# A change to a kernel

A Trainium2 kernel in raw Bass. Each change is traced through the code before it is run; then its result is given, and at the end why.

## The inputs

From the reference program:

~~~python
kernel_name = 'mk_gnn_preln_d2_gnn_r32_a3cde5'
~~~

The reference program's inputs, by name, type and shape:

~~~text
x: float32 [3125, 128]
src: int32 [100000]
dst: int32 [100000]
edge_weight: float32 [100000]
L0_gnn_ln1_g: float32 [128]
L0_gnn_ln1_b: float32 [128]
L0_gnn_W_head: float32 [128, 128]
L0_gnn_W_tail: float32 [128, 128]
L0_gnn_W_ent: float32 [128, 128]
L0_gnn_attn: float32 [1, 8, 16]
L0_gnn_ln2_g: float32 [128]
L0_gnn_ln2_b: float32 [128]
L0_gnn_W_ff1: float32 [512, 128]
L0_gnn_b_ff1: float32 [512]
L0_gnn_W_ff2: float32 [128, 512]
L0_gnn_b_ff2: float32 [128]
L1_gnn_W0: float32 [128, 128]
L1_gnn_b0: float32 [128]
L1_gnn_W1: float32 [128, 128]
L1_gnn_b1: float32 [128]
L1_gnn_W2: float32 [128, 128]
L1_gnn_b2: float32 [128]
~~~

## The kernel

This version passes the check below. Parts that the changes do not touch are left out, as marked.

~~~python
from contextlib import ExitStack
import concourse.bass as bass
from concourse import mybir
F32 = mybir.dt.float32
BF16 = mybir.dt.bfloat16
I32 = mybir.dt.int32
ALU = mybir.AluOpType
ACT = mybir.ActivationFunctionType
AX = mybir.AxisListType
P = 128
N_NODES = 3125
N_EDGES = 100000
F = 128
BN = 125
NB = N_NODES // BN
HEADS, HD = 8, 16
D_FF = 4 * F
FFC = D_FF // P
HOPS, ALPHA, SLOPE, EPS = 5, 0.15, 0.2, 1e-5
LAYERS = 3
TILES = -(-N_EDGES // P)
CHUNKS = 16
ITEM_COUNT = N_EDGES // P + NB
G = 4
SLOTS = 4
PER_ITER = G * SLOTS
ITEMS = -(-ITEM_COUNT // PER_ITER) * PER_ITER
ITERS = ITEMS // PER_ITER
GROUPS = ITERS * SLOTS
CI = ITEMS // CHUNKS
L = CI * P
GB = -(-GROUPS // P)
KB = -(-ITEMS // P)
BANK = 512
# ... lines 35 to 40 stand in the diff
AHEAD = SLOTS - 1
TABLES = HOPS - 1
WN = 5
WINDOWS = N_NODES // WN
# ... lines 45 to 56 left out
RING = 5
# ... lines 58 to 63 left out
ROUND = 1.5 * 2.0 ** 23
# ... lines 65 to 76 left out
def bank_buckets(k):
    return k * BPB, min(NB, (k + 1) * BPB)
PARTS = ((0, (BANKS + 1) // 2), ((BANKS + 1) // 2, BANKS))
def part_buckets(part):
    return part[0] * BPB, min(NB, part[1] * BPB)
def gnn_stack(nc, a, out):
    ctx = ExitStack()
    with ctx:
        def sb(name, shape, dt=F32):
            return ctx.enter_context(nc.sbuf_tensor(name, shape, dt))
        def sem(name):
# ... lines 88 to 96 stand in the diff
        packed = [dram(f"packed{k}", (TILES * P, 4)) for k in range(SORT_PASSES)]
        item_bucket_d = dram("item_bucket_d", (KB * P,), I32)
        item_key_d = dram("item_key_d", (CHUNKS, KB * P // CHUNKS, P))
        adj = dram("adj", (P, WINDOWS + WIN_SPARE, ROW))
        win_d = dram("win_d", (WIN_ITEMS,))
        cols_d = dram("cols_d", (P, 3 * WIN_ITEMS))
        dinv_d = dram("dinv_d", (N_NODES,))
# ... lines 104 to 107 left out
        h0 = sb("h0", [P, NB, F])
# ... lines 109 to 112 left out
        ex_it = sb("ex_it", [P, ITEMS, HEADS])
# ... lines 114 to 122 left out
        w_raw = raw[:, 0:3 * F].rearrange("p (k f) -> p k f", f=F)
        w_qkv = sb("w_qkv", [P, 3 * F])
        ff1_raw = raw[:, 3 * F:3 * F + D_FF].rearrange("p (c f) -> p c f", f=F)
        ff1_t = sb("ff1_t", [P, D_FF])
        ff2_raw = raw[:, 3 * F + D_FF:3 * F + 2 * D_FF]
        ff2_t = sb("ff2_t", [P, FFC, F])
        w_gcn = sb("w_gcn", [P, LAYERS, F])
        b_ff1 = sb("b_ff1", [P, FFC])
        rowvec = sb("rowvec", [P, 6, F])
        G1, B1, G2, B2, BFF2, ATTN = range(6)
        b_gcn = sb("b_gcn", [P, LAYERS])
# ... lines 134 to 157 left out
        U = sb("U", [P, 3 * L])
# ... lines 159 to 161 left out
        KEY_MAIN = L - P
        key = U[:, 0:KEY_MAIN]
        key_last = sb("key_last", [P, P])
        at = [0]
# ... lines 166 to 170 left out
        x_sb, na, nb_pad = node
        nb_ = nb_pad[:, 0:NB]
# ... lines 173 to 176 left out
        ga_wide = ga_flat.rearrange("p (s g f) -> p s g f", s=SLOTS, g=G)
# ... lines 178 to 183 left out
        dloc_b = hT[:, BN * G // 2:BN * G // 2 + KB * P // 2].bitcast(BF16)
        item_deg = ex_it[:].rearrange("p i h -> p (i h)")[:, 0:GB * BN * G].rearrange("p (k n g) -> p k n g", k=GB, g=G)
        dst_all = ga_flat[:, 0:TILES].bitcast(I32)
        dst_next = hT[:, TILES:2 * TILES].bitcast(I32)
        dst_allf = hT[:, 0:TILES]
        dst_allw = hT[:, 2 * TILES:3 * TILES]
        row_all = U[:, 0:3 * KB * P].bitcast(I32).rearrange("p (k n) -> p k n", k=KB)
# ... lines 191 to 196 stand in the diff
            n = shape[0] if len(shape) == 1 else shape[0] * shape[1]
            sort_at[0] += n
            assert sort_at[0] <= 2 * NB * F
            v = U[:, sort_at[0] - n:sort_at[0]]
            return v if len(shape) == 1 else v.rearrange("p (t c) -> p t c", c=shape[1])
        edges = sort_part(TILES, 4)
        s_raw = sort_part(TILES)
        s_digit = sort_part(TILES)
# ... lines 205 to 250 left out
        win_out = sem("win_out")
# ... lines 252 to 271 left out
        consts_in = sem("consts_in")
        dst_in = sem("dst_in")
        x_in = sem("x_in")
        masks_set = sem("masks_set")
# ... lines 276 to 280 left out
        rows_ready = sem("rows_ready")
# ... lines 282 to 286 left out
        key_out = sem("key_out")
        key_in = sem("key_in")
# ... lines 289 to 303 left out
        edges_copied = sem("edges_copied")
# ... lines 305 to 319 left out
        got_first = [sem(f"got_first{k}") for k in range(SLOTS)]
# ... lines 321 to 326 stand in the diff
        gcn_done = sem("gcn_done")
        msgs_ready = sem("msgs_ready")
        groups_done = sem("groups_done")
        step_link = sem("step_link")
# ... lines 331 to 339 left out
        table_out = sem("table_out")
# ... lines 341 to 357 left out
        x_again = sem("x_again")
# ... lines 359 to 373 left out
        def cut(*at):
            return list(zip(at[:-1], at[1:]))
        def msgs_before(s):
            return GROUPS + 1 + 2 * s * GROUPS
        def item_of(r, k, ahead=0):
            return r * PER_ITER + (k + ahead) * G
# ... lines 380 to 383 left out
        WIN_COUNT_AT, WIN_GATHER_AT, WIN_ROWS_AT, WIN_TURN_AT, WIN_OUT_AT = 8, 14, 22, 26, 31
        KEY_LOAD_AT, KEY_AT, KEY_AT2 = 33, 38, 40
        KEY_PER_ITER = CHUNKS // 4
        WHY_BOUNDED = "a count of the NB bounds at or below the item"
        WHY_WINDOWS = "a window or a spare row after them"
        def buckets_of(pe, i):
            _, b = nc.values_load_multi_w_load_instructions(bucket_row[0:1, bass.ds(i, G)], engines=(pe.engine,),
# ... lines 391 to 396 left out
        def turned_rows(v):
# ... lines 398 to 403 stand in the diff
        def _(sp):
            in_rows = {n: a[n][0:TILES * P].rearrange("(p t) -> p t", p=P) for n in FIELDS}
            sp.dma_start(dst_all, in_rows["dst"]).then_inc(dst_in, 16)
# ... lines 407 to 429 stand in the diff
                for n in range(SORT_PASSES):
                    sp.wait_ge(sort_moved, 16 * TILES * (n + 1))
                    sp.dma_start(edges, packed[n].rearrange("(p t) c -> p t c", p=P)).then_inc(sort_in, 16)
                sp.wait_ge(sort_split, 1)
# ... lines 434 to 459 stand in the diff
                                 allow_slow_non_contiguous=True).then_inc(win_out, 16)
                    sp.wait_ge(win_cols, 4)
# ... lines 462 to 477 stand in the diff
                        sp.dma_start(edge_fe[:, bass.ds(item_of(r, k), G), :],
                                     ga_wide[:, k, :, F:2 * F]).then_inc(stored[k], 16)
            sp.wait_ge(shares_ready, EXP_PARTS)
            for k in range(SLOTS):
                sp.wait_ge(stored[k], 16 * (ITERS + (k == SLOTS - 1)))
            with sp.Fori(0, ITERS) as r:
                for k in range(SLOTS):
                    sp.wait_ge(groups_done, r * SLOTS + (k + 1))
                    sp.dma_start(ga[:, k], edge_fe[:, bass.ds(item_of(r, k), G), :]).then_inc(loaded[k], 16)
# ... lines 487 to 489 left out
            for n in range(HOPS):
                if n:
                    with sp.Fori(0, BUILD_ITERS) as r:
                        for u in range(BSLOTS):
                            _, to = nc.values_load_multi_w_load_instructions(
                                target[0:1, bass.ds(win_item(n, r, u), BG)], engines=(sp.engine,), min_val=0,
                                max_val=WINDOWS + WIN_SPARE - 1, skip_runtime_bounds_check_because=WHY_WINDOWS)
                            sp.wait_ge(acc_ready, r * BSLOTS + (steps_before(n) + u + 2))
                            for j in range(BG):
# ... lines 499 to 508 stand in the diff
            sp.dma_start(dinv_d.rearrange("(b p) -> p b", p=BN), dinv[0:BN],
                         allow_slow_non_contiguous=True).then_inc(dinv_out, 16)
            buckets_d = adj[:, 0:WINDOWS, :].rearrange("p (q w) c -> p q (w c)", q=NB)
            def load_bucket(u, q):
                sp.dma_start(ring[u], buckets_d[:, bass.ds(q, 1), :].rearrange("p q c -> p (q c)")
                             ).then_inc(adj_in[u], 16)
            sp.wait_ge(hops_done, 1)
            for u in range(RING):
                if u == 3:
                    sp.wait_ge(dinv_out, 16)
                    sp.dma_start(dinv_row, dinv_d.partition_broadcast(P)).then_inc(dinv_in, 16)
                    sp.wait_ge(x_used, 1)
                if u == 4:
                    sp.wait_ge(ff2_done, BANKS)
                load_bucket(u, u)
            for n in range(LAYERS):
# ... lines 525 to 529 left out
                for r0, r1, ahead in passes:
                    with sp.Fori(r0, r1) as r:
# ... lines 532 to 534 left out
            for k in range(BANKS):
                b0, b1 = bank_buckets(k)
# ... lines 537 to 543 stand in the diff
            pool.wait_ge(masks_set, 1)
            pool.affine_select(out=ident[:], in_=ident[:], compare_op=ALU.not_equal, fill=1.0, base=0,
# ... lines 546 to 548 left out
            pool.iota(item_t[:], pattern=[[P, KB]], base=0, channel_multiplier=1).then_inc(masks_set, 1)
# ... lines 550 to 555 left out
            pool.iota(grp_i[:, 0, :].rearrange("p (k g) -> p k g", g=G), pattern=[[G * P, GB], [1, G]],
                      base=G * (P - 1), channel_multiplier=-G).then_inc(masks_set, 1)
# ... lines 558 to 563 stand in the diff
                          allow_small_or_imprecise_dtypes=True).then_inc(sort_masks, 1)
                pool.memset(s_lower, 1.0).then_inc(sort_masks, 1)
# ... lines 566 to 568 left out
                for n in range(SORT_PASSES):
                    with pool.Fori(0, TILES) as r:
                        pool.wait_ge(sort_ranked, r + (n * TILES + 1))
# ... lines 572 to 574 left out
                pool.wait_ge(sort_moved, 16 * TILES * SORT_PASSES)
# ... lines 576 to 578 left out
            for k in range(KB):
                pool.indirect_dma_start(row_all[:, k, :], None, tiles,
                                        bass.IndirectOffsetOnAxis(ap=item_t[:, k:k + 1], axis=0)).then_inc(rows_in, 16)
            def gather_pass(before, table, to, r0=0, r1=ITERS):
                with pool.Fori(r0, r1) as r:
                    for k in range(SLOTS):
                        pool.wait_ge(staged, r * SLOTS + (before + k + 1))
                        pool.sem_inc(begun, 1)
                        for j in range(G - (k == SLOTS - 1 and r0 >= FULL_ITERS)):
                            landed = got if table is tab_he else (got_first, got_second, got, got)[j]
                            pool.indirect_dma_start(
                                to[:, k, j, :], None, table,
                                bass.IndirectOffsetOnAxis(ap=stage[:, k, j:j + 1], axis=0)).then_inc(landed[k], 16)
            pool.wait_ge(table_out, 2 * 16)
            gather_pass(0, tab_he, ga_wide, 0, WIN_GATHER_AT)
            pool.wait_ge(win_known, 1)
            for k in range(KW):
                pool.indirect_dma_start(win_all[:, k, :].bitcast(I32), None, tiles,
                                        bass.IndirectOffsetOnAxis(ap=win_t[:, k:k + 1], axis=0)).then_inc(win_rows_in, 16)
# ... lines 598 to 618 left out
            chain(g.tensor_copy(wrow[0:1, WIN_ITEMS - 1:], wtmp[:, WIN_ITEMS - 1:]))
            chain(g.tensor_tensor(wtmp, wtmp, wrow[0:1], ALU.subtract))
# ... lines 621 to 627 stand in the diff
        def _(act):
            def std(n, part=(0, BANKS)):
                c0, c1 = part_buckets(part)
                act.wait_ge(var_ready, n)
                nc.scalar.activation(stat[0:BN, 2, c0:c1], stat[0:BN, 1, c0:c1], ACT.Sqrt).then_inc(std_ready, 1)
            def turn_out(n, part):
                for k in range(*part):
                    b0, b1 = bank_buckets(k)
                    act.wait_ge(turned, n * BANKS + k + 1)
                    nc.scalar.copy(hT[:, b0 * BN:b1 * BN], bank(k, (b1 - b0) * BN)).then_inc(turned_out, 1)
            def stage_group(r, k, ahead=0):
                to = (k + ahead) % SLOTS
                nc.scalar.copy(stage[:, to, :], src_it[:, bass.ds(item_of(r, k, ahead), G)]).then_inc(staged, 1)
            def stage_pass(s):
                with act.Fori(0, ITERS) as r:
# ... lines 643 to 648 stand in the diff
                turn_out(0, part_)
                if n == 0:
                    for v, to in enumerate((dloc, w_it)):
                        act.wait_ge(rows_turned, v + 1)
                        nc.scalar.copy(to[:], turned_rows(v)).then_inc(items_ready, 1)
            for q, (b0, b1) in enumerate(PROJ):
                act.wait_ge(proj_done, q + 1)
                for col, to in ((0, na), (2, x_sb)):
                    nc.scalar.copy(to[0:BN, b0:b1, :], proj_view(q, col)).then_inc(proj_out, 1)
# ... lines 658 to 665 left out
            def score_groups(r0, r1):
                with act.Fori(r0, r1) as r:
                    for k in range(SLOTS):
                        act.wait_ge(hot_turned, r * SLOTS + (k + 1))
                        nc.scalar.copy(hot_t[:, k % 2], bank(k % 2)[0:BN].rearrange("p (g e) -> p g e", g=G)
                                       ).then_inc(hot_t_out, 1)
                        act.wait_ge(scores_done, r * SLOTS + (SLOTS + k))
                        act.wait_ge(stored[(k + AHEAD) % SLOTS], r * 16 + 16)
                        stage_group(r, k, AHEAD)
            score_groups(0, WIN_TURN_AT)
            for n in range(4):
# ... lines 677 to 683 stand in the diff
                j0, j1 = n * BPB, min(CI, (n + 1) * BPB)
                act.wait_ge(score_turned, n + 1)
                nc.scalar.copy(e_sc[:, j0 * P:j1 * P], bank(n % BANKS, (j1 - j0) * P)).then_inc(score_out, 1)
            for n in range(EXP_PARTS):
                act.wait_ge(shifted, n + 1)
                w = L // EXP_PARTS
# ... lines 690 to 695 left out
            for n in range(EXP_PARTS):
                act.wait_ge(shifted, EXP_PARTS + n + 1)
# ... lines 698 to 708 stand in the diff
                    nc.scalar.activation(dinv[0:BN], dinv[0:BN], ACT.Sqrt).then_inc(std_ready, 1)
            std(5, PARTS[0])
            turn_out(1, PARTS[0])
            std(6, PARTS[1])
            for part_ in PARTS:
                if part_[0]:
                    turn_out(1, part_)
                for q in range(*part_):
                    b0, b1 = bank_buckets(q)
# ... lines 718 to 720 left out
                    for c in range(FFC):
                        act.wait_ge(ff1_done, q * FFC + c + 1)
                        nc.scalar.activation(ffa[:, c, 0:n], bank(c, n), ACT.Relu,
                                             bias=b_ff1[:, c:c + 1]).then_inc(ff1_out, 1)
# ... lines 725 to 727 left out
            for n in range(LAYERS):
                with act.Fori(0, NB // RING) as r:
                    for u in range(RING):
                        act.wait_ge(conv_scaled, r * RING + (n * NB + u + 1))
                        nc.scalar.activation(turned_q[:, u, :], turned_q[:, u, :],
                                             ACT.Relu if n < LAYERS - 1 else ACT.Identity,
                                             bias=b_gcn[:, n:n + 1]).then_inc(conv_out, 1)
        @block.tensor
        def _(pe):
# ... lines 737 to 763 left out
            def turn(n, rows_, part):
                pe.wait_ge(h_ready, len(PARTS) * n + PARTS.index(part) + 1)
                for k in range(*part):
                    b0, b1 = bank_buckets(k)
# ... lines 768 to 778 left out
            with pe.If(pe.value_load(disorder[0:1, 0:1], min_val=0, max_val=TILES * P) != 0):
                pe.wait_ge(sort_masks, 3)
                for n in range(SORT_PASSES):
                    pe.wait_ge(sort_counted, n + 1)
                    nc.tensor.matmul(bank(0, RADIX), ones[:], s_count, start=True, stop=True).then_inc(sort_summed, 1)
                    with pe.Fori(0, TILES) as r:
                        pe.wait_ge(sort_hot, r + (n * TILES + 1))
                        nc.tensor.matmul(bank(1, RADIX), s_lower, s_hot, start=True, stop=True)
                        nc.tensor.matmul(bank(2, RADIX), ones[:], s_hot, start=True, stop=True).then_inc(sort_prefix, 1)
                pe.wait_ge(sort_ranked, TILES * SORT_PASSES)
            pe.wait_ge(consts_in, 16 * LOADS)
            for k in range(3):
                nc.tensor.transpose(bank(0)[:, k * F:(k + 1) * F], w_raw[:, k, :], ident[:])
            for c in range(FFC):
                nc.tensor.transpose(bank(1)[:, c * P:(c + 1) * P], ff1_raw[:, c, :], ident[:])
            for c in range(FFC):
                t = nc.tensor.transpose(bank(2)[:, c * F:(c + 1) * F], ff2_raw[:, c * P:(c + 1) * P], ident[:])
# ... lines 796 to 804 stand in the diff
                t.then_inc(rows_turned, 1)
            pe.wait_ge(items_ready, 2)
            turn(0, na, PARTS[1])
            pe.wait_ge(turned_out, BANKS)
            pe.wait_ge(src_ready, 1)
            for q, (b0, b1) in enumerate(PROJ):
# ... lines 811 to 819 left out
            pe.wait_ge(slide_set, 1)
# ... lines 821 to 837 left out
            def score_groups(r0, r1):
                with pe.Fori(r0, r1) as r:
                    for k in range(SLOTS):
                        pe.wait_ge(msgs_ready, r * SLOTS + (k + 1))
                        for j in range(G):
                            t = nc.tensor.transpose(bank(k % 2)[0:BN, j * P:(j + 1) * P], hot[:, k, j, :], ident[:])
                        t.then_inc(hot_turned, 1)
                        buckets = buckets_of(pe, item_of(r, k))
                        pe.wait_ge(hot_t_out, r * SLOTS + (k + 1))
                        pe.wait_ge(scores_done, r * SLOTS + (SLOTS + k - 1))
                        for j, b in enumerate(buckets):
                            mm = nc.tensor.matmul(bank(2 + k % 2)[:, j * F:(j + 1) * F], hot_t[:, k % 2, j, :],
                                                  nb_pad[0:BN, bass.ds(b, 1), :].rearrange("p b f -> p (b f)"),
                                                  start=True, stop=True)
                        mm.then_inc(tails_ready, 1)
# ... lines 853 to 868 left out
            pe.wait_ge(scores_done, SLOTS + GROUPS)
            by_chunk = ex_it[:].rearrange("p (j c) h -> p j (c h)", c=CHUNKS)
            for n in range(-(-CI // BPB)):
                if n >= BANKS:
                    pe.wait_ge(score_out, n - BANKS + 1)
# ... lines 874 to 885 left out
            for n in range(-(-CI // BPB)):
# ... lines 887 to 889 left out
                if n >= BANKS:
                    pe.wait_ge(exp_out, n - BANKS + 1)
# ... lines 892 to 896 left out
            for n in range(HOPS):
                if n:
                    pe.wait_ge(sums_out, n * BANKS)
                clear(range(BANKS))
                sum_pass(n)
            for part_ in PARTS:
# ... lines 903 to 905 left out
                pe.wait_ge(turned_out, BANKS + part_[1])
                for q in range(*part_):
                    b0, b1 = bank_buckets(q)
# ... lines 909 to 925 left out
            for k in range(BANKS):
                pe.wait_ge(turned_out, 2 * BANKS + k + 1)
                b0, b1 = bank_buckets(k)
# ... lines 929 to 932 left out
            pe.wait_ge(table_ready, 1 + BANKS)
# ... lines 934 to 956 left out
        def _(dve):
            count = [0]
            def link(ins):
                count[0] += 1
                ins.then_inc(dve_link, 1)
                dve.wait_ge(dve_link, count[0])
# ... lines 963 to 965 left out
            def layernorm(to, x, scratch, n, part=(0, BANKS)):
                c0, c1 = part_buckets(part)
                to, x, scratch = (y[0:BN, c0:c1] for y in (to, x, scratch))
# ... lines 969 to 1029 left out
            def message_groups(s, r0, r1):
                with dve.Fori(r0, r1) as r:
                    for k in range(SLOTS):
                        dve.wait_ge(got_first[k], led_at(s, r))
                        dve.wait_ge(got_second[k], led_at(s, r))
                        dve.wait_ge(got[k], got_at(s, r, k, r0))
# ... lines 1036 to 1046 left out
            def sort_edges():
# ... lines 1048 to 1058 left out
                for n in range(SORT_PASSES):
# ... lines 1060 to 1071 left out
                    steps, before = [0], sort_count[0]
                    STEPS = 8 + 4 * (n == 0)
                    with dve.Fori(0, TILES) as r:
                        def step(ins):
                            steps[0] += 1
                            ins.then_inc(sort_link, 1)
                            dve.wait_ge(sort_link, r * STEPS + (before + steps[0]))
# ... lines 1079 to 1081 left out
                        dve.wait_ge(sort_prefix, r + (n * TILES + 1))
# ... lines 1083 to 1101 left out
                        dve.wait_ge(sort_moved, r * 16 + 16 * (n * TILES + 1))
# ... lines 1103 to 1109 left out
            dve.sem_inc(scores_done, SLOTS)
# ... lines 1111 to 1145 left out
            v.tensor_scalar(item_t[:], item_f[:, 2, :], float(TILES - 1), None, ALU.min).then_inc(tiles_known, 1)
# ... lines 1147 to 1149 left out
            link(v.scalar_tensor_tensor(out=grp_f[:, 0, :], in0=grp_f[:, 1, :], scalar=float(CI),
# ... lines 1151 to 1154 left out
            link(v.tensor_reduce(grp_f[:, 1, :], grp_hot[:], AX.X, ALU.add))
            tt(grp_hot[:], grp_f[:, 1, :].unsqueeze(2).to_broadcast(by_group),
               thr[:, 0, 0:NB].unsqueeze(1).to_broadcast(by_group), ALU.is_equal)
            dve.wait_ge(weights_turned, 1)
# ... lines 1159 to 1165 stand in the diff
            for n, part_ in enumerate(PARTS):
                c0, c1 = part_buckets(part_)
                layernorm(na, h0, nb_, 2 + n, part_)
                tt(na[0:BN, c0:c1], na[0:BN, c0:c1], over_nodes(G1, c1 - c0), ALU.mult)
                v.tensor_tensor(na[0:BN, c0:c1], na[0:BN, c0:c1], over_nodes(B1, c1 - c0), ALU.add).then_inc(h_ready, 1)
                if n == 0:
# ... lines 1172 to 1180 stand in the diff
            for q, (b0, b1) in enumerate(PROJ):
                dve.wait_ge(proj_out, 2 * (q + 1))
                v.tensor_copy(nb_[0:BN, b0:b1, :], proj_view(q, 1)).then_inc(tails_out, 1)
                v.tensor_scalar(fe_a[0:BN, b0:b1, :], proj_view(q, 2), ALPHA, None,
# ... lines 1185 to 1187 left out
            dve.wait_ge(key_out, 16 * (P // CHUNKS))
# ... lines 1189 to 1191 left out
            with dve.Fori(0, ITERS) as r:
                for k in range(SLOTS):
                    dve.wait_ge(hots_used, r * SLOTS + (k + 1))
                    v.tensor_tensor(hot_b[:, k], dloc_b[:, bass.ds(item_of(r, k), G)].unsqueeze(1).to_broadcast([P, BN, G]),
# ... lines 1196 to 1200 left out
            link(v.tensor_scalar(log_deg[0:BN], log_deg[0:BN], 1.0 / HD, None, ALU.mult))
            v.tensor_tensor(nb_[0:BN, 0:NB], nb_[0:BN, 0:NB], over_f(log_deg[0:BN]), ALU.mult).then_inc(scaled, 1)
# ... lines 1203 to 1208 stand in the diff
                        onehots(hot, r, k, 1).then_inc(msgs_ready, 1)
                        heads = ga_wide[:, k, :, 0:F]
                        dve.wait_ge(got[k], got_at(0, r, k, r0))
# ... lines 1212 to 1228 stand in the diff
            run_deg, before_deg = stat[0:BN, 0, :], stat[0:BN, 1, :]
            link(v.tensor_tensor_scan(run_deg, ones[0:BN, 0:NB], deg_n[0:BN], 0.0, ALU.mult, ALU.add))
# ... lines 1231 to 1250 left out
            v.tensor_scalar(win_t[:], win_it[:], float(TILES - 1), None, ALU.min).then_inc(win_known, 1)
# ... lines 1252 to 1265 left out
            dve.wait_ge(key_in, 16 * 2 * CHUNKS)
            link(v.memset(gap[:], 0.0))
            tt(gap[:, 1:half], key[:, 1:half], key[:, 0:half - 1], ALU.not_equal)
            score_groups(KEY_AT, KEY_AT2)
            tt(gap[:, half:KEY_MAIN], key[:, half:], key[:, half - 1:KEY_MAIN - 1], ALU.not_equal)
            tt(gap[:, KEY_MAIN:KEY_MAIN + 1], key_last[:, 0:1], key[:, KEY_MAIN - 1:], ALU.not_equal)
            tt(gap[:, KEY_MAIN + 1:L], key_last[:, 1:], key_last[:, :-1], ALU.not_equal)
            link(v.tensor_scalar(gap[:], gap[:], -BIG, None, ALU.mult))
            score_groups(KEY_AT2, FULL_ITERS)
            link(v.tensor_reduce(ends[:, 1:2], gap[:, 0:L], AX.X, ALU.min))
# ... lines 1276 to 1281 stand in the diff
            dve.sem_inc(key_free, 1)
            dve.wait_ge(score_out, -(-CI // BPB))
            def scan_carried(n, to, gaps, data, last, back, summing=False):
                none = 0.0 if summing else -BIG
                ops = (ALU.mult, ALU.add) if summing else (ALU.add, ALU.max)
                link(v.tensor_tensor_scan(to, gaps, data, none, *ops))
                v.tensor_copy(ends[:, 0:1], last).then_inc(ends_ready, 1)
                dve.wait_ge(ends_turned, n + 1)
                link(v.tensor_copy(rows[:], small[0:1, 0:4 * P].rearrange("o (k c h) -> o k h c", k=4, h=HEADS)))
# ... lines 1291 to 1293 left out
                gates, new, run, cut = (carry[0:1, k, :].rearrange("o (h c) -> o h c", h=HEADS) for k in range(4))
# ... lines 1295 to 1304 left out
                if summing:
                    link(v.tensor_scalar(cut, cut, -1.0, 1.0, ALU.mult, ALU.add))
                    v.tensor_tensor(to_col, cut, run, ALU.mult).then_inc(carry_ready, 1)
# ... lines 1308 to 1328 left out
            for n in range(-(-CI // BPB)):
                j0, j1 = n * BPB, min(CI, (n + 1) * BPB)
                dve.wait_ge(exp_turned, n + 1)
                v.tensor_copy(ex_it[:, j0 * CHUNKS:j1 * CHUNKS, :].rearrange("p i h -> p (i h)"),
                              bank(n % BANKS, (j1 - j0) * P)).then_inc(exp_out, 1)
            dve.wait_ge(exp_out, -(-CI // BPB))
            dve.sem_inc(acc_ready, 1)
            for n in range(HOPS):
# ... lines 1337 to 1348 left out
                for k in range(BANKS):
                    b0, b1 = bank_buckets(k)
                    v.tensor_tensor(na[0:BN, b0:b1], bank(k, (b1 - b0) * F)[0:BN].rearrange("p (b f) -> p b f", f=F),
                                    fe_a[0:BN, b0:b1], ALU.add).then_inc(sums_out, 1)
                dve.wait_ge(sums_out, (n + 1) * BANKS)
# ... lines 1354 to 1356 left out
                if n == HOPS - 2:
                    dve.wait_ge(std_ready, 4)
                    link(v.reciprocal(dinv[0:BN], dinv[0:BN]))
# ... lines 1360 to 1366 stand in the diff
                tt(nb_[0:BN, c0:c1], nb_[0:BN, c0:c1], over_nodes(G2, c1 - c0), ALU.mult)
                v.tensor_tensor(nb_[0:BN, c0:c1], nb_[0:BN, c0:c1], over_nodes(B2, c1 - c0), ALU.add).then_inc(h_ready, 1)
            tt(h0[0:BN], na[0:BN], x_sb[0:BN], ALU.add)
            tt(h0[0:BN], h0[0:BN], over_nodes(BFF2), ALU.add)
            dve.sem_inc(x_used, 1)
            for q in range(BANKS):
                b0, b1 = bank_buckets(q)
                dve.wait_ge(ff2_done, q + 1)
                v.tensor_tensor(h0[0:BN, b0:b1, :], h0[0:BN, b0:b1, :],
                                bank(4 + q % 2, (b1 - b0) * F)[0:BN].rearrange("p (b f) -> p b f", f=F),
                                ALU.add).then_inc(ff2_out, 1)
            dve.wait_ge(ff2_out, BANKS)
            for n, part_ in enumerate(PARTS):
                c0, c1 = part_buckets(part_)
                layernorm(na, h0, nb_, 7 + n, part_)
                v.tensor_scalar(na[0:BN, c0:c1], na[0:BN, c0:c1], 0.0, None, ALU.max).then_inc(h_ready, 1)
            for k in range(BANKS):
                b0, b1 = bank_buckets(k)
# ... lines 1385 to 1390 left out
            def add_loops(n, r, u):
                dve.wait_ge(adj_in[u % RING], r * 16 + 16 * (n * (NB // RING) + u // RING + 1))
                own = cells_of(u % RING)[:, :, bass.ds(r * RING + u, 1), :].rearrange("p w b d -> p w (b d)")
# ... lines 1394 to 1399 left out
            def next_rows(n, r, u):
                dve.wait_ge(next_done, r * RING + (n * NB + u + 1))
                to = (na, nb_)[n % 2][0:BN, bass.ds(r * RING + u, 1), :].rearrange("p b f -> p (b f)")
# ... lines 1403 to 1437 left out
~~~

## The check

Each version is built for the chip and then run in the instruction-level simulator with its race detector on. The run must end, and the outputs must be finite and agree with the reference within bounds. A version can fail by a data race, a semaphore race, a deadlock, NaN or inf, wrong values, a read of memory that it has not written, or a refusal by the build. The simulator fills memory that was never written with NaN and refuses most reads of bytes that still belong to an earlier tile. The race detector takes semaphore waits and drains, with what follows from them, as order. Queue order serves between TensorE's matmuls and transposes, except in the row-tile case below; on another engine it does not order a compute instruction's write after an earlier compute instruction's read, whatever the distance. It also counts as data races, when nothing orders them, two engines on one PSUM bank and 32-partition quadrant, reads included; two matmuls from different row tiles of one tiling mode into one bank and quadrant; and two Pool instructions in which different Q7 cores both read or both write the same 16 partitions, the cores being counted from each operand's start partition. A wait on an engine's compute instruction covers its earlier compute instructions. Most reads of SBUF or PSUM bytes last written under another tensor's name are refused, padding included.

## Change 1, to the kernel above

~~~diff
--- before.py
+++ after.py
@@ -35,6 +35,8 @@
 BPB = BANK // F
 BANKS = -(-NB // BPB)
 BIG = 1e30
+EVEN = BN // 16 * 16
+EVEN_TILES = TILES // 16 * 16
 PAD_ITEMS = ITEMS - ITEM_COUNT
 FULL_ITERS = ITERS - PAD_ITEMS
 assert PAD_ITEMS < CI and CI == ITERS
@@ -88,9 +90,9 @@
             return ctx.enter_context(nc.semaphore(name))
         def dram(name, shape, dt=F32):
             return nc.dram_tensor(name, shape, dt, kind="Internal").ap()
-        tab_he = dram("tab_he", (N_NODES, 2 * F))
+        tab_he = dram("tab_he", (P * NB, 2 * F))
         edge_fe = dram("edge_fe", (P, ITEMS, F))
-        tab_f = dram("tab_f", (N_NODES, F))
+        tab_f = dram("tab_f", (P * NB, F))
         FIELDS = ("src", "dst", "edge_weight")
         srt = dram("sorted", (TILES, len(FIELDS), P), I32)
         plain = [dram("sorted_" + n, (TILES, P), I32) for n in FIELDS]
@@ -191,6 +193,7 @@
         row_i = [row_all[:, :, n * P:(n + 1) * P] for n in range(2)]
         row_w = U[:, 0:3 * KB * P].rearrange("p (k n) -> p k n", k=KB)[:, :, 2 * P:3 * P]
         row_f = [ga_flat[:, TILES + k * KB * P:TILES + (k + 1) * KB * P].rearrange("p (k e) -> p k e", e=P) for k in range(3)]
+        row_b = nb_.rearrange("p b f -> p (b f)")[:, 0:KB * P].rearrange("p (k e) -> p k e", e=P)
         assert 3 * KB * P <= NB * F and TILES + 3 * KB * P <= SLOTS * G * 2 * F
         sort_at = [0]
         def sort_part(*shape):
@@ -321,6 +324,7 @@
         got_second = [sem(f"got_second{k}") for k in range(SLOTS)]
         zeros_set = sem("zeros_set")
         slide_set = sem("slide_set")
+        rest_set = sem("rest_set")
         scores_done = sem("scores_done")
         tails_out = sem("tails_out")
         sums_out = sem("sums_out")
@@ -398,6 +402,8 @@
             return ps[:, (4, 6, 0)[v] * BANK:(4, 6, 0)[v] * BANK + KB * P]
         def nodes_of(table):
             return table.rearrange("(b p) f -> p b f", p=BN)
+        def rows_of(table):
+            return table.rearrange("(p b) f -> p b f", p=P)
         LOADS = 3 + 3 + LAYERS + 6 + LAYERS
         block = ctx.enter_context(nc.Block())
         @block.sync
@@ -407,23 +413,12 @@
             sp.dma_start(dst_next, a["dst"][1:TILES * P + 1].rearrange("(p t) -> p t", p=P)).then_inc(dst_in, 16)
             for k, n in enumerate(FIELDS):
                 of = a[n] if n != "edge_weight" else a[n].bitcast(I32)
-                sp.dma_start(srt[:, k, :], of[0:TILES * P].rearrange("(t e) -> t e", e=P)).then_inc(edges_copied, 16)
-            sp.dma_start(h0[0:BN], nodes_of(a["x"])).then_inc(x_in, 16)
-            loads = [(w_raw[:, k, :], a[n]) for k, n in enumerate(("L0_gnn_W_head", "L0_gnn_W_tail", "L0_gnn_W_ent"))]
-            loads += [(ff1_raw[:], a["L0_gnn_W_ff1"].rearrange("(c p) f -> p c f", p=P)),
-                      (ff2_raw[:], a["L0_gnn_W_ff2"]),
-                      (b_ff1[:], a["L0_gnn_b_ff1"].rearrange("(c p) -> p c", p=P))]
-            loads += [(w_gcn[:, k, :], a[f"L1_gnn_W{k}"]) for k in range(LAYERS)]
-            for k, n in ((G1, "L0_gnn_ln1_g"), (B1, "L0_gnn_ln1_b"), (G2, "L0_gnn_ln2_g"), (B2, "L0_gnn_ln2_b"),
-                         (BFF2, "L0_gnn_b_ff2")):
-                loads.append((rowvec[:, k, :], a[n].partition_broadcast(P)))
-            loads.append((rowvec[:, ATTN, :], a["L0_gnn_attn"].rearrange("a h d -> (a h d)").partition_broadcast(P)))
-            loads += [(b_gcn[:, k:k + 1], a[f"L1_gnn_b{k}"].rearrange("(p o) -> p o", o=1)) for k in range(LAYERS)]
-            assert len(loads) == LOADS
-            for to, of in loads:
-                sp.dma_start(to, of, allow_slow_non_contiguous=True).then_inc(consts_in, 16)
+                for t0, t1 in ((0, EVEN_TILES), (EVEN_TILES, TILES)):
+                    sp.dma_start(srt[t0:t1, k, :], of[t0 * P:t1 * P].rearrange("(t e) -> t e", e=P)
+                                 ).then_inc(edges_copied, 16)
             sp.wait_ge(order_known, 1)
-            sp.wait_ge(edges_copied, 16 * 3)
+            sp.wait_ge(rest_set, 1)
+            sp.wait_ge(edges_copied, 16 * 6)
             with sp.If(sp.value_load(disorder[0:1, 0:1], min_val=0, max_val=TILES * P) != 0):
                 sp.dma_start(s_raw.bitcast(I32), in_rows["src"]).then_inc(sort_in, 16)
                 sp.dma_start(s_digit, in_rows["edge_weight"]).then_inc(sort_in, 16)
@@ -434,26 +429,26 @@
                 for k, v in enumerate((s_raw, s_digit, dst_allw)):
                     sp.dma_start(plain[k].rearrange("t e -> (t e)").rearrange("(p t) -> p t", p=P),
                                  v.bitcast(I32)).then_inc(edges_copied, 16)
-                sp.wait_ge(edges_copied, 16 * 6)
+                sp.wait_ge(edges_copied, 16 * 9)
                 for k in range(len(FIELDS)):
                     sp.dma_start(srt[:, k, :], plain[k]).then_inc(edges_copied, 16)
-                sp.wait_ge(edges_copied, 16 * 9)
+                sp.wait_ge(edges_copied, 16 * 12)
             sp.sem_inc(edges_sorted, 1)
             sp.wait_ge(tiles_known, 1)
             sp.dma_start(item_bucket_d.rearrange("(k p) -> p k", p=P), item_b[:],
                          allow_slow_non_contiguous=True).then_inc(bucket_out, 16)
             sp.wait_ge(bucket_out, 16)
             sp.dma_start(bucket_row[:], item_bucket_d.rearrange("(a n) -> a n", a=1)).then_inc(bucket_in, 16)
-            sp.wait_ge(rows_ready, 3)
+            sp.wait_ge(rows_ready, 2)
             steps = P // CHUNKS
             for n in range(steps):
                 sp.dma_start(item_key_d.rearrange("c (k n) e -> n c k e", n=steps)[n],
                              row_f[1][n * CHUNKS:(n + 1) * CHUNKS]).then_inc(key_out, 16)
             sp.sem_inc(stored[SLOTS - 1], 16)
             sp.wait_ge(table_ready, 1)
-            sp.dma_start(nodes_of(tab_he[:, 0:F]), na[0:BN]).then_inc(table_out, 16)
-            sp.dma_start(nodes_of(tab_he[:, F:2 * F]), x_sb[0:BN]).then_inc(table_out, 16)
-            for r0, r1 in cut(0, WIN_OUT_AT, *range(KEY_LOAD_AT, KEY_LOAD_AT + 5), FULL_ITERS, ITERS):
+            sp.dma_start(rows_of(tab_he[:, 0:F]), na).then_inc(table_out, 16)
+            sp.dma_start(rows_of(tab_he[:, F:2 * F]), x_sb).then_inc(table_out, 16)
+            for r0, r1 in cut(0, WIN_OUT_AT, FULL_ITERS, ITERS):
                 if r0 == WIN_OUT_AT:
                     sp.wait_ge(win_known, 1)
                     sp.dma_start(win_d.rearrange("(k p) -> p k", p=P), win_f[:, 0, :],
@@ -462,16 +457,6 @@
                     for n in range(3):
                         sp.dma_start(cols_d[:, n * WIN_ITEMS:(n + 1) * WIN_ITEMS].rearrange("p (k e) -> p k e", e=P),
                                      win_to[n]).then_inc(win_out, 16)
-                if r0 == KEY_LOAD_AT:
-                    sp.wait_ge(key_out, 16 * steps)
-                    sp.wait_ge(win_out, 64)
-                if KEY_LOAD_AT <= r0 < KEY_LOAD_AT + 4:
-                    for c in range((r0 - KEY_LOAD_AT) * KEY_PER_ITER, (r0 - KEY_LOAD_AT + 1) * KEY_PER_ITER):
-                        own = item_key_d[c].rearrange("r e -> (r e)")
-                        sp.dma_start(key[c * HEADS:(c + 1) * HEADS, :],
-                                     own[0:KEY_MAIN].partition_broadcast(HEADS)).then_inc(key_in, 16)
-                        sp.dma_start(key_last[c * HEADS:(c + 1) * HEADS, :],
-                                     own[KEY_MAIN:L].partition_broadcast(HEADS)).then_inc(key_in, 16)
                 with sp.Fori(r0, r1) as r:
                     for k in range(SLOTS):
                         sp.wait_ge(got[k], got_at(0, r, k, r0))
@@ -499,10 +484,9 @@
                                 sp.dma_start(adj[:, bass.ds(to[j], 1), :].rearrange("p w c -> p (w c)"),
                                              win_acc[:, u, j, :]).then_inc(acc_out[u], 16)
                 if n < HOPS - 1:
-                    for k in range(BANKS):
-                        b0, b1 = bank_buckets(k)
-                        sp.wait_ge(sums_out, n * BANKS + k + 1)
-                        sp.dma_start(nodes_of(tab_f)[:, b0:b1], na[0:BN, b0:b1]).then_inc(table_out, 16)
+                    b0, b1 = part_buckets(PARTS[0])
+                    sp.wait_ge(sums_out, n * BANKS + PARTS[0][1])
+                    sp.dma_start(rows_of(tab_f)[:, b0:b1], na[:, b0:b1]).then_inc(table_out, 16)
             for u in range(BSLOTS):
                 sp.wait_ge(acc_out[u], 16 * BG * (BUILD_HOPS * BUILD_ITERS + 1))
             sp.wait_ge(dinv_ready, 1)
@@ -537,7 +521,7 @@
                 sp.wait_ge(next_out, (LAYERS - 1) * NB + b1)
                 sp.dma_start(nodes_of(out)[:, b0:b1], na[0:BN, b0:b1]).then_inc(y_out, 16)
             sp.wait_ge(y_out, 16 * BANKS)
-            sp.wait_ge(table_out, 16 * (2 + TABLES * BANKS))
+            sp.wait_ge(table_out, 16 * (2 + TABLES * len(PARTS)))
         @block.gpsimd
         def _(pool):
             pool.memset(ident[:], 0.0).then_inc(masks_set, 1)
@@ -558,6 +542,9 @@
             pool.memset(slide[:], 0.0).then_inc(masks_set, 1)
             pool.wait_ge(masks_set, MASKS)
             pool.memset(slide[:, P - 1:P], 1.0).then_inc(slide_set, 1)
+            pool.wait_ge(slide_set, 1)
+            pool.memset(U[P - 32:P, 0:2 * NB * F], 0.0).then_inc(rest_set, 1)
+            pool.wait_ge(rest_set, 1)
             pool.wait_ge(order_known, 1)
             with pool.If(pool.value_load(disorder[0:1, 0:1], min_val=0, max_val=TILES * P) != 0):
                 pool.iota(s_iota, pattern=[[1, RADIX]], base=0, channel_multiplier=0,
@@ -621,7 +608,7 @@
             chain(g.tensor_tensor(of_steps[1], of_steps[1], spares, ALU.add))
             g.tensor_copy(target[:], wtmp).then_inc(targets_ready, 1)
             for s in range(1, HOPS):
-                pool.wait_ge(table_out, 16 * (2 + s * BANKS))
+                pool.wait_ge(table_out, 16 * (2 + s * len(PARTS)))
                 for r0, r1 in cut(0, FULL_ITERS, ITERS):
                     gather_pass(staged_before(s), tab_f, ga, r0, r1)
         @block.scalar
@@ -643,6 +630,21 @@
                     for k in range(SLOTS):
                         act.wait_ge(groups_done, r * SLOTS + (s * GROUPS + k + 1))
                         stage_group(r, k)
+            for p0, p1 in ((0, EVEN), (EVEN, BN)):
+                act.dma_start(h0[p0:p1], nodes_of(a["x"])[p0:p1]).then_inc(x_in, 16)
+            loads = [(w_raw[:, k, :], a[n]) for k, n in enumerate(("L0_gnn_W_head", "L0_gnn_W_tail", "L0_gnn_W_ent"))]
+            loads += [(ff1_raw[:], a["L0_gnn_W_ff1"].rearrange("(c p) f -> p c f", p=P)),
+                      (ff2_raw[:], a["L0_gnn_W_ff2"]),
+                      (b_ff1[:], a["L0_gnn_b_ff1"].rearrange("(c p) -> p c", p=P))]
+            loads += [(w_gcn[:, k, :], a[f"L1_gnn_W{k}"]) for k in range(LAYERS)]
+            for k, n in ((G1, "L0_gnn_ln1_g"), (B1, "L0_gnn_ln1_b"), (G2, "L0_gnn_ln2_g"), (B2, "L0_gnn_ln2_b"),
+                         (BFF2, "L0_gnn_b_ff2")):
+                loads.append((rowvec[:, k, :], a[n].partition_broadcast(P)))
+            loads.append((rowvec[:, ATTN, :], a["L0_gnn_attn"].rearrange("a h d -> (a h d)").partition_broadcast(P)))
+            loads += [(b_gcn[:, k:k + 1], a[f"L1_gnn_b{k}"].rearrange("(p o) -> p o", o=1)) for k in range(LAYERS)]
+            assert len(loads) == LOADS
+            for to, of in loads:
+                act.dma_start(to, of, allow_slow_non_contiguous=True).then_inc(consts_in, 16)
             std(1)
             for n, part_ in enumerate(PARTS):
                 std(2 + n, part_)
@@ -677,7 +679,18 @@
                 act.wait_ge(win_turned, n + 1)
                 nc.scalar.copy(win_to[n], ps[:, 4 * BANK:4 * BANK + WIN_ITEMS].rearrange("p (k e) -> p k e", e=P)
                                ).then_inc(win_cols, 1)
-            score_groups(WIN_TURN_AT, ITERS)
+            for r0, r1 in cut(WIN_TURN_AT, *range(KEY_LOAD_AT, KEY_LOAD_AT + 5), ITERS):
+                if r0 == KEY_LOAD_AT:
+                    act.wait_ge(key_out, 16 * (P // CHUNKS))
+                    act.wait_ge(win_out, 64)
+                if KEY_LOAD_AT <= r0 < KEY_LOAD_AT + 4:
+                    for c in range((r0 - KEY_LOAD_AT) * KEY_PER_ITER, (r0 - KEY_LOAD_AT + 1) * KEY_PER_ITER):
+                        own = item_key_d[c].rearrange("r e -> (r e)")
+                        act.dma_start(key[c * HEADS:(c + 1) * HEADS, :],
+                                      own[0:KEY_MAIN].partition_broadcast(HEADS)).then_inc(key_in, 16)
+                        act.dma_start(key_last[c * HEADS:(c + 1) * HEADS, :],
+                                      own[KEY_MAIN:L].partition_broadcast(HEADS)).then_inc(key_in, 16)
+                score_groups(r0, r1)
             act.wait_ge(key_free, 1)
             act.wait_ge(win_out, 64)
             for n in range(-(-CI // BPB)):
@@ -698,11 +711,15 @@
                 nc.scalar.activation(e_sc[:, n * w:(n + 1) * w], e_sc[:, n * w:(n + 1) * w],
                                      ACT.Exp).then_inc(shares_ready, 1)
             act.wait_ge(exp_out, -(-CI // BPB))
-            act.dma_start(x_sb[0:BN], nodes_of(a["x"])).then_inc(x_again, 16)
+            for p0, p1 in ((0, EVEN), (EVEN, BN)):
+                act.dma_start(x_sb[p0:p1], nodes_of(a["x"])[p0:p1]).then_inc(x_again, 16)
             act.wait_ge(win_out, 64)
             act.dma_start(wrow, win_d.partition_broadcast(P)).then_inc(wrow_in, 16)
             act.dma_start(U[:, cols_at:cols_at + 3 * WIN_ITEMS], cols_d).then_inc(cols_in, 16)
             for s in range(1, HOPS):
+                b0, b1 = part_buckets(PARTS[1])
+                act.wait_ge(sums_out, s * BANKS)
+                act.dma_start(rows_of(tab_f)[:, b0:b1], na[:, b0:b1]).then_inc(table_out, 16)
                 stage_pass(s)
                 if s == 1:
                     act.wait_ge(var_ready, 4)
@@ -796,9 +813,10 @@
             t.then_inc(weights_turned, 1)
             pe.wait_ge(weights_ready, 3)
             turn(0, na, PARTS[0])
-            pe.wait_ge(rows_ready, 2)
+            pe.wait_ge(rows_ready, 1)
             for v, rows_ in enumerate((row_f[2], row_w, row_f[0])):
                 if v == 2:
+                    pe.wait_ge(rows_ready, 3)
                     pe.wait_ge(turned_out, PARTS[0][1])
                 for k in range(KB):
                     t = nc.tensor.transpose(turned_rows(v)[:, k * P:(k + 1) * P], rows_[:, k, :], ident[:])
@@ -1159,7 +1177,8 @@
             v.tensor_copy(w_qkv[:], bank(0, 3 * F)).then_inc(weights_ready, 1)
             v.tensor_copy(ff1_t[:], bank(1)).then_inc(weights_ready, 1)
             v.tensor_copy(ff2_t[:].rearrange("p c f -> p (c f)"), bank(2)).then_inc(weights_ready, 1)
-            dve.wait_ge(x_in, 16)
+            dve.wait_ge(x_in, 32)
+            dve.wait_ge(rest_set, 1)
             dve.wait_ge(edges_sorted, 1)
             layernorm(h0, h0, na, 1)
             link(v.tensor_scalar(h0[0:BN], h0[0:BN], 0.0, None, ALU.max))
@@ -1172,9 +1191,16 @@
                     dve.wait_ge(rows_in, KB * 16)
                     v.tensor_tensor(row_f[2], row_i[1], item_f[:, 3, :].unsqueeze(2).to_broadcast([P, KB, P]),
                                     ALU.subtract).then_inc(rows_ready, 1)
-                    v.tensor_copy(row_f[0], row_i[0]).then_inc(rows_ready, 1)
                     v.scalar_tensor_tensor(out=row_f[1], in0=row_i[1], scalar=float(KEY), op0=ALU.mult,
                                            in1=item_f[:, 1, :].unsqueeze(2).to_broadcast([P, KB, P]),
+                                           op1=ALU.add).then_inc(rows_ready, 1)
+                    link(v.tensor_copy(row_f[0], row_i[0]))
+                    link(v.tensor_scalar(row_b, row_f[0], -(BN - 1) / 2, 1.0 / BN, ALU.add, ALU.mult))
+                    link(v.tensor_scalar(row_b, row_b, ROUND, None, ALU.add))
+                    link(v.tensor_scalar(row_b, row_b, -ROUND, None, ALU.add))
+                    link(v.scalar_tensor_tensor(out=row_f[0], in0=row_b, scalar=-float(BN), in1=row_f[0], op0=ALU.mult,
+                                                op1=ALU.add))
+                    v.scalar_tensor_tensor(out=row_f[0], in0=row_f[0], scalar=float(NB), in1=row_b, op0=ALU.mult,
                                            op1=ALU.add).then_inc(rows_ready, 1)
             dve.wait_ge(rows_turned, 3)
             v.tensor_copy(src_it[:], turned_rows(2)).then_inc(src_ready, 1)
@@ -1203,6 +1229,11 @@
             attn_ps = bank(7, F)
             link(v.tensor_copy(attn_ps, rowvec[:, ATTN, :]))
             onehots(hot, 0, 0).then_inc(msgs_ready, 1)
+            def reduce_scores(r, k):
+                dve.wait_ge(step_link, r * (3 * SLOTS) + (3 * k + 3))
+                v.tensor_reduce(ex_it[:, bass.ds(item_of(r, k), G), :],
+                                ga_wide[:, k % SLOTS, :, 0:F].rearrange("p g (h d) -> p g h d", h=HEADS),
+                                AX.X, ALU.add).then_inc(scores_done, 1)
             def score_groups(r0, r1):
                 with dve.Fori(r0, r1) as r:
                     for k in range(SLOTS):
@@ -1212,17 +1243,16 @@
                         dve.wait_ge(tails_ready, r * SLOTS + (k + 1))
                         v.tensor_tensor(heads, heads, bank(2 + k % 2).rearrange("p (g f) -> p g f", g=G),
                                         ALU.mult).then_inc(step_link, 1)
+                        if k or r0:
+                            reduce_scores(r, k - 1)
                         dve.wait_ge(step_link, r * (3 * SLOTS) + (3 * k + 1))
                         v.scalar_tensor_tensor(out=heads, in0=heads, scalar=SLOPE, in1=heads, op0=ALU.mult,
                                                op1=ALU.max).then_inc(step_link, 1)
                         dve.wait_ge(step_link, r * (3 * SLOTS) + (3 * k + 2))
                         v.tensor_tensor(heads, heads, attn_ps.unsqueeze(1).to_broadcast([P, G, F]),
                                         ALU.mult).then_inc(step_link, 1)
-                        dve.wait_ge(step_link, r * (3 * SLOTS) + (3 * k + 3))
-                        v.tensor_reduce(ex_it[:, bass.ds(item_of(r, k), G), :],
-                                        heads.rearrange("p g (h d) -> p g h d", h=HEADS),
-                                        AX.X, ALU.add).then_inc(scores_done, 1)
-            score_groups(0, WIN_COUNT_AT)
+            score_groups(0, 1)
+            score_groups(1, WIN_COUNT_AT)
             ends_at, ends_i, junk = win_tmp
             dve.wait_ge(table_out, 32)
             by_window = ends_at.rearrange("p (b j) -> p b j", j=WPB)
@@ -1276,6 +1306,7 @@
             link(v.tensor_copy(ends[:, 2:3], key[:, 0:1]))
             link(v.tensor_copy(ends[:, 3:4], key_last[:, P - 1:P]))
             score_groups(FULL_ITERS, ITERS)
+            reduce_scores(ITERS - 1, SLOTS - 1)
             dve.wait_ge(scores_done, SLOTS + GROUPS)
             for k in range(SLOTS):
                 dve.wait_ge(stored[k], 16 * (ITERS + (k == SLOTS - 1)))
@@ -1360,7 +1391,7 @@
                     v.tensor_tensor(dinv[0:BN], dinv[0:BN], w_deg[0:BN], ALU.mult).then_inc(dinv_ready, 1)
             dve.sem_inc(hops_done, 1)
             tt(na[0:BN], na[0:BN], h0[0:BN], ALU.add)
-            dve.wait_ge(x_again, 16)
+            dve.wait_ge(x_again, 32)
             for n, part_ in enumerate(PARTS):
                 c0, c1 = part_buckets(part_)
                 layernorm(nb_, na, h0, 5 + n, part_)
~~~

### Trace

1. The hunks, in order.
- `EVEN` = 125//16·16 = 112. `TILES` = 782, so `EVEN_TILES` = 768.
- `tab_he` and `tab_f` grow to 128·25 = 3200 rows.
- New view `row_b` over `nb_`. `ITEMS` = 816, `KB` = 7, so it has 896 columns.
- New semaphore `rest_set`; new view `rows_of`, with row = p·25 + b.
- SP: the `srt` copies are split, six DMAs on `edges_copied`; the `x` and constant loads are removed; a `rest_set` wait is added.
- SP: `edges_copied` waits become 16·6, 9, 12; `rows_ready` 3→2; `tab_he` stores use all 128 partitions; `KEY_LOAD_AT` cuts are dropped.
- SP: the key loads are removed.
- SP: one `tab_f` store per hop, PARTS[0] only.
- SP final wait and Pool wait on `table_out` use `len(PARTS)`.
- Pool: memset of `U[96:128, 0:6400]`, incrementing `rest_set`.
- ACT: takes the `x` loads (split), constant loads and key loads, a split `x_sb` reload, and the PARTS[1] `tab_f` store.
- PE: `rows_ready` waits become 1, then 3.
- DVE: `x_in` 32, `rest_set`, source-index remap, delayed `reduce_scores`, `x_again` 32.

2. Are the simple counts right? `edges_copied` receives six DMAs = 96, then three = 144, then three = 192. Each wait is for the full total issued, and SP issues the next group only after it. `x_in` and `x_again` receive two DMAs each, and the waits are 32. `consts_in` keeps `LOADS` = 18 DMAs. All totals match.

3. Does the memset cover what the full-partition stores read? Partitions 125..127 of `na` and `x_sb` are now read. `sort_part` asserts `<= 2 * NB * F` in `U`, and the memset spans those 6400 columns, which fits `x_sb` and `na` being the first two of `node`. The definition of `node` is left out. Ordering of the memset: SP waits `rest_set` before the sort loads; DVE waits `rest_set` before `layernorm(h0, h0, na, 1)`; Pool waits on it itself. `row_all` in `U[:, 0:2688]` is gathered by Pool after that wait. Start partition 96 with 32 partitions is one quadrant. The pad rows 3125..3199 are never indexed, by step 5.

4. `rows_ready` order. The new increments are `row_f[2]` (1), `row_f[1]` (2), remapped `row_f[0]` (3). PE waits 1 for `row_f[2]` and `row_w`; DVE's increment follows `rows_in`, which covers `row_w`. PE waits 3 for `row_f[0]`. SP waits 2 for `row_f[1]`. Each wait names the right writer. Is `row_b` free? `nb_` is scratch of `layernorm(na, h0, nb_, 2, PARTS[0])`, whose `link`/`tt` waits precede it; the body is left out. The last remap instruction reads `row_b`, columns 0..895 (buckets 0..6), unlinked. PARTS[1]'s layernorm writes buckets 16..24 only. The next write of those columns, `tensor_copy(nb_...)`, follows `dve.wait_ge(rows_turned, 3)`, which follows `rows_ready` 3. That wait orders the overwrite.

5. The remap. Node s = b·125 + p. (s − 62)/125 = b + (p − 62)/125, with the fraction inside ±0.496, so adding and removing `ROUND` gives b. Then p = s − 125b and the row is p·25 + b. For s = 3124: b = 24, p = 124, row 3124. For s = 130: b = 1, p = 5, row 126. This matches `rows_of`.

6. Does the delayed reduce deadlock or misindex? For k = 0, r ≥ 1, `reduce_scores(r, -1)` waits `step_link` ≥ 12r, already reached; it writes item 16r − 4 and reads slot 3. `score_groups(0, 1)` skips only group −1, and the trailing call supplies group 203, so the total stays 4 + 204. With g = 4r + k, the value 4 + g + 1 marks the reduce of group g.
- PE for group g waits 4 + g − 1, the reduce of g−2, issued in DVE's group g−1. That needs `tails_ready` of g−1.
- ACT for group g waits 4 + g, the reduce of g−1, issued in DVE's group g after `tails_ready` g+1. That needs `hot_t_out` g+1, which ACT issues before its wait.
- PSUM bank 2 + k%2 is last read in group g−2, before the reduce PE waits for.
No cycle forms, and slot reuse still hangs on the reduce that reads the slot.

7. The key loads on ACT. They wait `key_out` and `win_out` 64. SP reaches `WIN_OUT_AT` = 31 after its trip 30, and needs `win_cols` 4, given by ACT at trip 26; ACT is at 33. `key` overwrites `U`, read by the `tab_he` stores; gathers follow `table_out` 32, and ACT's `scores_done` waits follow gathers. DVE waits `key_in` 512 = 32 DMAs. Ordering is inherited through these waits.

8. `table_out` by hand. `BANKS` = 7, PARTS = (0,4), (4,7), buckets 0..16 and 16..25. After `tab_he` the count is 32. Hop 0: SP stores at `sums_out` ≥ 4, ACT at ≥ 7; Pool waits 64. The hop-1 sums need gathers after Pool's wait, so no later increment can fill 64. The values 96, 128, 160 follow likewise, and 160 = 16·(2 + 4·2) is SP's final wait. Pool's 32 and DVE's 32 are passed long before hop 0. Two issuing queues on one semaphore are harmless here, since each wait is for the full total; the Trainium skill's "DMA: Bandwidth & Descriptors" says only the full count means landed.

9. Do the new table stores race? ACT reaches its store for s without passing SP's hop-n build loop. It writes `tab_f` after `sums_out` ≥ 7s, whose sums consumed every gather of hop s−1 through the message waits, which are left out. The next write of `na` needs hop-s gathers, behind Pool's `table_out` wait. After the last hop, `tt(na, na, h0)` lies behind the same chain. Could ACT block? `sums_out` 7 needs hop 0, fed by SP's `loaded` DMAs, and not by later ACT work; `wrow` and `cols` loads are issued before. For s = 2, ACT first waits `var_ready` 4, whose producer is left out; `std_ready` 4 is consumed only at hop 3.

10. Partitions 125..127 during hops. The `tab_f` stores read `na[125:128]`, previously unread. `key`, `e_sc` and the `cols_d` load write `U` on all partitions. `cols_at` is left out, so overlap of that load with `na` cannot be formed. An overlap would already collide with DVE's writes to `na[0:BN]`, which share those columns. Writes to `U` by the score phase precede `exp_out`, and so precede `sums_out`. Stale contents may be large but land only in unread rows.

11. Weighing. No count disagrees, no cycle was found, and the remap is exact. The riskiest new access is the 128-partition read of `na` and `x_sb`, closed by `pool.memset(U[P - 32:P, 0:2 * NB * F], 0.0)` with the `rest_set` waits. Next is ACT's `tab_f` store, closed by `act.wait_ge(sums_out, s * BANKS)`. The residual risk lies in the unprinted layout of `node`. The version is expected to pass.

Verdict before the run: it passes the check (chance of passing: 72 in 100).

### Result

The version passed the check. It also gave the right result on a Trainium2 chip.

## Why change 1 passed

A near version failed with a data race:

~~~text
RaceCondition: Serialization hazard (Pool instruction with Q7 core 6 writing SBUF partitions 96-111 then Pool instruction with Q7 core 0 writing SBUF partitions 96-111): the earlier instruction is Pool instruction #15 and engine Pool is only synchronized with Pool instructions through #14 when the current instruction issues; two Q7 cores both reading, or both writing, the same 16 SBUF partitions at the same time can corrupt data and hang the Pool engine (seen on trn2 hardware). Make the Pool engine wait for the earlier instruction's completion before it issues the current one.
Earlier instruction:
[cut]
~~~

From that version to this one:

~~~diff
--- before.py
+++ after.py
@@ -543,4 +543,5 @@
             pool.wait_ge(masks_set, MASKS)
             pool.memset(slide[:, P - 1:P], 1.0).then_inc(slide_set, 1)
+            pool.wait_ge(slide_set, 1)
             pool.memset(U[P - 32:P, 0:2 * NB * F], 0.0).then_inc(rest_set, 1)
             pool.wait_ge(rest_set, 1)
~~~

The fragile place is the new Pool instruction `pool.memset(U[P - 32:P, 0:2 * NB * F], 0.0)`, whose operand starts at partition 96. The check's rule: two Pool instructions race when nothing orders them and different Q7 cores both read or both write the same 16 partitions, with cores counted from each operand's start partition. Counted so, core 0 writes partitions 96-111 of `U`. In the instruction before it, `pool.memset(slide[:, P - 1:P], 1.0)`, core 6 writes them (96/16 = 6). Different tensors do not help.

`pool.wait_ge(slide_set, 1)` makes Pool wait for the `slide` memset to complete. The near version lacks only that line, and its message shows core 6, then core 0, on 96-111. The pair is likely these two memsets: `pool.wait_ge(masks_set, MASKS)` likely orders through #14, leaving #15 as the `slide` memset. That memset also stands in the earlier kernel, where the memset of `U` from partition 96 did not follow it.

`pool.wait_ge(rest_set, 1)` likely guards the next Pool instructions likewise (removal not run). The near version on a chip: not run.

The trace in hindsight. Steps 5, 6 and 8 carried the forecast; rows 3124 and 126, 204 groups and `table_out` 160 recount correctly.

The trace missed the line the near version isolates. Step 1 lists the Pool hunk without `pool.wait_ge(slide_set, 1)`. Step 3 checks the memset's columns and what follows it, and notes "one quadrant", never testing the Q7-core rule against the preceding `slide` memset. Step 11 names another access as riskiest.

Steps 3 and 10 rested on the left-out `node` and `cols_at`, step 4 on the `layernorm` body, step 9 on left-out message waits and the `var_ready` producer. The pass settles these doubts for this run: no unwritten read, race or deadlock.

To carry over. When a change adds a Pool instruction whose operand starts at a partition other than its Pool neighbours' start, count the Q7 cores from each start partition. Look for a completion wait both before and after it, even when the tensors differ.
